# A change to a kernel

A Trainium2 kernel in raw Bass. Each change is traced through the code before it is run; then its result is given, and at the end why.

## The inputs

The reference program's inputs, by name, type and shape:

~~~text
x: float32 [50000, 128]
src: int32 [25000]
dst: int32 [25000]
edge_attr_16: float32 [25000, 16]
edge_attr_64: float32 [25000, 64]
edge_weight: float32 [25000]
L0_gnn_W1: float32 [128, 128]
L0_gnn_att_src1: float32 [4, 32]
L0_gnn_att_dst1: float32 [4, 32]
L0_gnn_W_edge1: float32 [16, 128]
L0_gnn_att_edge1: float32 [4, 32]
L0_gnn_bias1: float32 [128]
L0_gnn_W2: float32 [128, 128]
L0_gnn_att_src2: float32 [4, 32]
L0_gnn_att_dst2: float32 [4, 32]
L0_gnn_W_edge2: float32 [16, 128]
L0_gnn_att_edge2: float32 [4, 32]
L0_gnn_bias2: float32 [128]
L2_gnn_Wm1: float32 [320, 128]
L2_gnn_bm1: float32 [128]
L2_gnn_Wm2: float32 [128, 128]
L2_gnn_bm2: float32 [128]
L2_gnn_Wu1: float32 [256, 128]
L2_gnn_bu1: float32 [128]
L2_gnn_Wu2: float32 [128, 128]
L2_gnn_bu2: float32 [128]
L2_gnn_gamma: float32 [128]
L2_gnn_beta: float32 [128]
L3_gnn_fc1_w: float32 [128, 128]
L3_gnn_fc1_b: float32 [128]
L3_gnn_fc2_w: float32 [128, 128]
L3_gnn_fc2_b: float32 [128]
L3_gnn_conv_w: float32 [3, 128, 128]
~~~

## The kernel

This version passes the check below. Parts that the changes do not touch are left out, as marked.

~~~python
from contextlib import ExitStack
import concourse.bass as bass
from concourse import mybir
F32 = mybir.dt.float32
I32 = mybir.dt.int32
BF16 = mybir.dt.bfloat16
U32 = mybir.dt.uint32
ALU = mybir.AluOpType
ACT = mybir.ActivationFunctionType
AX_X = mybir.AxisListType.X
N, E, D, H = 50000, 25000, 128, 4
P = 128
CH = D // H
# ... lines 14 to 17 left out
WA = D + 2 * H
U = 14
NB = T // U
G, S = 4, 4
# ... lines 22 to 34 left out
ALPHA, THETA, GCN_LAYERS = 0.1, 0.5, 3
# ... lines 36 to 41 left out
def row(vec):
    return vec.rearrange("(a n) -> a n", a=1).to_broadcast([P, D])
def slots(t):
    return t[:, :].unsqueeze(1).to_broadcast([P, S, D])
def phase_setup(nc, net, inp):
# ... lines 47 to 49 left out
    with nc.cleanup_on_exit():
# ... lines 51 to 82 left out
        with nc.Block("setup") as block:
            @block.sync
            def _(sp):
# ... lines 86 to 127 left out
                edge_load(dst_i[:, :].unsqueeze(2), one(inp["dst"]), 1)
                edge_load(net.src[:, :].unsqueeze(2), one(inp["src"]), 1)
                edge_load(net.ew[:, :].unsqueeze(2), one(inp["edge_weight"]), 1)
# ... lines 131 to 152 left out
            def _(v):
# ... lines 154 to 169 left out
                for a in range(4):
                    for h in range(H):
                        r = slice(h * CH, (h + 1) * CH)
                        nc.vector.tensor_copy(att_blocks[r, a, h:h + 1], att[r, a:a + 1])
                link(nc.vector.tensor_copy(bm2_wide[:, :], bm2[:, :].to_broadcast([P, P])))
# ... lines 175 to 180 left out
                for i in range(2):
                    for h in range(H):
                        r = slice(h * CH, (h + 1) * CH)
# ... lines 184 to 201 left out
                for name in net.parts:
# ... lines 203 to 213 left out
                    link(nc.vector.tensor_copy(net.parts[name][:, :, :], split[:, 2:3, :].to_broadcast([P, S, D])))
                    if name == "b2":
                        link(nc.vector.tensor_copy(net.b2_wide[:, :, 0:D], split[:, 2:3, :].to_broadcast([P, 2, D])))
# ... lines 217 to 243 left out
                for j in range(2 * H):
                    link(nc.vector.tensor_tensor(prod[:, :, :], ea[:, :, :],
                                                 wae[:, j:j + 1, :].to_broadcast([P, T, KE16]), ALU.mult))
# ... lines 247 to 305 left out
def allocate(nc, net):
    sb = lambda name, shape, dt=F32: nc.alloc_sbuf_tensor(name, shape, dt)
    dram = lambda name, shape, dt=F32: nc.dram_tensor(name, shape, dt, kind="Internal").ap()
    net.w = {name: sb(f"w_{name}", [P, P]) for name in
             ("Wm1a", "Wm1b", "Wu1a", "Wm2u", "bm2u", "Wu2", "fc1", "fc2", "conv0", "conv1", "conv2", "conv_lone")}
# ... lines 311 to 313 left out
        net.w[name] = sb(f"w_{name}", [P, 1])
    for name, _ in ROW_BIASES:
        net.w[name] = sb(f"w_{name}", [P, D])
    net.parts = {name: sb(f"parts_{name}", [P, S, D], BF16) for name in ("b2", "bu2", "fc2_b", "bm1", "fc1_b_row")}
    net.b2_wide = sb("b2_wide", [P, 2, WA], BF16)
    net.ident = sb("ident", [P, P])
    net.eps = sb("eps", [P, 1])
    net.later, net.earlier, net.earlier_mask = (sb(n, [P, P]) for n in ("later", "earlier", "earlier_mask"))
    net.src, net.own_row = sb("src_cols", [P, T], I32), sb("own_row", [P, T], I32)
    net.own_idx, net.dst_idx, net.q, net.r = (sb(n, [P, T], I32) for n in
                                             ("own_idx", "dst_idx", "q", "r"))
    net.own_idx_u = sb("own_idx_u", [P, T], U32)
    net.dst, net.cont, net.ends, net.not_end, net.first, net.last, net.ew, net.dinv = (
        sb(n, [P, T]) for n in ("dst", "cont", "ends", "not_end", "first", "last", "ew", "dinv"))
    net.a_edge = sb("a_edge", [P, 2 * H, T])
    net.seg = sb("seg", [P, 2 * H + 1, T])
    net.carry = sb("carry", [P, WA])
    net.XD = dram("XD", (EP, D))
    net.J1, net.J2 = dram("J1", (EP, 5)), dram("J2", (EP, 5))
    net.TAB = dram("TAB", (R * R, 2), I32)
    net.iota_r = sb("iota_r", [P, R])
    net.ones, net.ones_b, net.above = sb("ones", [P, P]), sb("ones_b", [P, P], BF16), sb("above", [P, P], BF16)
    net.upper, net.shift = sb("upper", [P, P]), sb("shift", [P, P])
    net.s, net.home2, net.home3 = (sb(n, [P, T], I32) for n in ("s", "home2", "home3"))
    net.S = Net()
    net.S.cont, net.S.first, net.S.ew = (sb(n, [P, T]) for n in ("s_cont", "s_first", "s_ew"))
    net.S.r, net.S.q, net.S.s, net.S.own_idx = (sb(n, [P, T], I32) for n in ("s_r", "s_q", "s_s", "s_own_idx"))
    net.S.later = sb("s_later", [P, P])
    NT = N + EP
    net.first_end, net.S.first_end = sb("first_end", [P, 1], I32), sb("s_first_end", [P, 1], I32)
    net.ad, net.pself = sb("node_scores", [P, 2 * H, T]), sb("p_self", [P, H, T])
    net.T1, net.T2 = dram("T1", (N, WA)), dram("T2", (N + EP, WA))
    net.AD1, net.RG = dram("AD1", (EP, WA)), dram("RG", (EP, D + H))
    net.XHX, net.HD = dram("XHX", (N + 2 * EP, D)), dram("HD", (EP, D))
    net.C1, net.C2, net.C3 = dram("C1", (EP + 1, D)), dram("C2", (EP + 1, D)), dram("C3", (EP, D))
    net.PS, net.RM, net.CNT = dram("PS", (EP, D)), dram("RM", (EP, D)), dram("CNT", (T, P))
    net.X3D, net.X0D = dram("X3D", (EP, D)), dram("X0D", (EP, D))
    net.GT = [dram(f"GT{i}", (2 * EP, D)) for i in range(3)]
    net.RC = [dram(f"RC{i}", (EP, D)) for i in range(3)]
    net.EA64 = dram("EA64", (EP, KE64))
def owner_scan(nc, link, net, values, out):
    J = values.shape[1]
    link(nc.vector.tensor_tensor(values, values, net.ends[:, :].unsqueeze(1).to_broadcast([P, J, T]), ALU.mult))
    for j in range(J):
        last = nc.vector.tensor_tensor_scan(out[:, j, ::-1], net.not_end[:, ::-1], values[:, j, ::-1], 0.0, ALU.mult, ALU.add)
# ... lines 359 to 363 left out
        last = nc.vector.scalar_tensor_tensor(out=out[:, j, :], in0=net.last[:, :], scalar=net.carry[:, j:j + 1],
                                              in1=out[:, j, :], op0=ALU.mult, op1=ALU.add)
    link(last)
def phase_own_rows(nc, net):
    with nc.cleanup_on_exit():
        tmp, r = (nc.alloc_sbuf_tensor(n_, [P, 1, T], F32) for n_ in ("r_tmp", "r_found"))
        ps = nc.alloc_psum_tensor("rows_ps", [P, 512], F32)
        v_step, r_carried = nc.alloc_semaphore("rows_vector_step"), nc.alloc_semaphore("r_carried")
# ... lines 372 to 434 left out
def phase_tables(nc, net, packed, place, src_u, dst_u, fetch):
    with nc.cleanup_on_exit():
# ... lines 437 to 452 left out
        with nc.Block("tables") as block:
# ... lines 454 to 535 left out
            def _(act):
                act.wait_ge(ready, 1)
                for k in range(NB):
# ... lines 539 to 546 left out
                    for t_ in (d_low, d_high):
                        whole = t_[:, k % 2, :, :].rearrange("p u r -> p (u r)")
                        last = nc.scalar.activation(whole, whole, ACT.Relu, bias=1.0, scale=-1.0)
# ... lines 550 to 631 left out
        last = nc.vector.bn_stats(out[:, j:j + 2, :].rearrange("p j k -> p (j k)"), rows_[:, j:j + 2, :].rearrange("p j d -> p d j"))
# ... lines 633 to 731 left out
def take_root(c, act, net, part, i):
# ... lines 733 to 735 left out
    for g in groups:
        act.wait_ge(c.aggregated[i][g // c.per], at_value(c, it, g))
        c.nc.scalar.activation(c.std[g][:, i, :], c.stats[g][:, i, :, 2], ACT.Sqrt, bias=net.eps[:, 0:1], scale=1.0 / D).then_inc(c.rooted[i][g // c.per], 1)
# ... lines 739 to 748 left out
def turn_group(c, net, src, ps, width=D):
    for j in range(S):
        last = c.nc.tensor.transpose(ps[0:width, j * P:(j + 1) * P], src[:, j, 0:width], net.ident[:, :])
    return last
def row_product(c, srcT, weight, ps, net=None, bias=None):
# ... lines 754 to 757 left out
        last = nc.tensor.matmul(ps[:, j * P:(j + 1) * P], srcT[:, j, :], weight, start=bias is None, stop=bias is None or j == S - 1)
# ... lines 759 to 763 left out
        last = c.nc.tensor.matmul(ps[:, j * 2 * H:(j + 1) * 2 * H], srcT[:, j, :], weight, start=True, stop=True)
    return last
def gat_rows_act(c, net, act, part, rows, done, waits, store):
# ... lines 767 to 770 left out
    for g in groups:
# ... lines 772 to 774 left out
        nc.scalar.activation(rows[g][:, :, 0:D], blocks(c.psB[g]), ACT.Copy)
        nc.scalar.activation(rows[g][:, :, D:WA], c.psA[g][:, 0:S * 2 * H].rearrange("p (j d) -> p j d", j=S), ACT.Copy
# ... lines 777 to 823 left out
def phase_front(nc, net, inp, name, first, count, on_pool):
    w = net.w
    XR, TR, YR, MV = 8, 4, 7, 4
    with nc.cleanup_on_exit():
# ... lines 828 to 841 left out
        inside = lambda m: 0 <= m < count
        last_group = lambda m: first + m == NODE_GROUPS - 1
        with nc.Block(name) as block:
# ... lines 845 to 916 left out
            def _(act):
                def root(i, m):
                    if inside(m):
                        k = m % MV
                        act.wait_ge(taken[i], m + 1)
                        nc.scalar.activation(std[:, i, k, :, 0], stats[:, i, k, :, 2], ACT.Sqrt, bias=net.eps[:, 0:1], scale=1.0 / D).then_inc(rooted[i], 1)
                def rows_out(m, done, ps, rows_, outs, made):
# ... lines 924 to 926 left out
                    for k in range(2):
                        last = nc.scalar.activation(rows_[:, m % TR, 2 * k:2 * k + 2, :].rearrange(FLAT), ps[k][:, 0:2 * WA], ACT.Copy)
                    last.then_inc(made, 1)
                for n in range(count + 6):
# ... lines 931 to 946 left out
                    if inside(m):
                        act.wait_ge(inverted[1], m + 1)
                        after(act, x2_made, m, 3)
                        for j in range(S):
                            last = nc.scalar.activation(h1[:, m % 3, j, :], x2[:, m % YR, j, :], ACT.Relu, bias=nmr[:, 1, m % MV, j, :], scale=std[:, 1, m % MV, j, :])
# ... lines 952 to 985 left out
class Tail:
    STEPS = NODE_GROUPS + 7
    XR, HR, X3R, MV = 8, 3, 8, 4
    def __init__(self, nc, net, out):
        self.nc, self.net, self.out = nc, net, out
# ... lines 991 to 1010 left out
        which = [i for i in range(3) if 0 <= n - self.BEHIND[i] < NODE_GROUPS]
# ... lines 1012 to 1031 left out
        inside = lambda m: 0 <= m < NODE_GROUPS
# ... lines 1033 to 1098 left out
    def scalar_step(self, act, n):
        nc, w, ps = self.nc, self.net.w, self.ps
        inside = lambda m: 0 <= m < NODE_GROUPS
        def roots():
            now, k = self.norms(n), n % self.MV
            if now is not None:
                act.wait_ge(self.taken, n + 1)
                nc.scalar.activation(self.std[:, k, now, :, 0], self.stats[:, k, now, :, 2], ACT.Sqrt, bias=self.net.eps[:, 0:1], scale=1.0 / D
                                     ).then_inc(self.rooted, 1)
        def normed(i, m, out, rows_, func, made):
            at = m + self.BEHIND[i]
            act.wait_ge(self.inverted, at + 1)
            for j in range(S):
                last = nc.scalar.activation(out[:, j, :], rows_[:, j, :], func, bias=self.nmr[:, at % self.MV, i, j, :], scale=self.std[:, at % self.MV, i, j, :])
# ... lines 1113 to 1121 left out
        if inside(m):
            act.wait_ge(self.x0_done, m + 1)
            after(act, self.g2_made, m, 3)
            nc.scalar.activation(self.rows(self.x0T, 3, m), ps["F"][:, :], ACT.Relu, bias=w["fc1_b"][:, 0:1], scale=1.0 / X0_SCALE).then_inc(self.x0T_made, 1)
# ... lines 1126 to 1134 left out
        if inside(m):
            act.wait_ge(self.h2_turned, m + 1)
            after(act, self.u_done, m, 2)
            nc.scalar.activation(self.rows(self.h2T, 2, m), ps["T"][:, :], ACT.Copy).then_inc(self.h2T_made, 1)
# ... lines 1139 to 1149 left out
        if inside(m):
            act.wait_ge(self.h3_turned, m + 1)
            after(act, self.x0_done, m, 2)
            nc.scalar.activation(self.rows(self.h3T, 2, m), ps["T"][:, :], ACT.Copy).then_inc(self.h3T_made, 1)
    def tensor_step(self, pe, n):
        nc, net, w, ps = self.nc, self.net, self.net.w, self.ps
        inside = lambda m: 0 <= m < NODE_GROUPS
# ... lines 1157 to 1220 left out
def phase_light_and_tail(nc, net, out):
# ... lines 1222 to 1226 left out
    with nc.cleanup_on_exit():
# ... lines 1228 to 1239 left out
        with nc.Block("light_and_tail") as block:
# ... lines 1241 to 1279 left out
            def _(v):
                nc.vector.memset(zero[:, :], 0.0).then_inc(cleared, 1)
                def sums(n):
# ... lines 1283 to 1285 left out
                    nc.vector.tensor_tensor(got, got, s_.ew[:, g * S:(g + 1) * S].unsqueeze(2).to_broadcast([P, S, D]), ALU.mult).then_inc(weighed, 1)
# ... lines 1287 to 1378 left out
def phase_segments(nc, net, packed, got_s, got_d):
    s_ = net.S
    with nc.cleanup_on_exit():
        sb = lambda name, shape, dt=F32: nc.alloc_sbuf_tensor(name, shape, dt)
        tmp, ordered, got = sb("so_tmp", [P, 3, T]), sb("ordered", [P, 5, T]), sb("own_src_got", [P, 3, T], I32)
        with nc.cleanup_on_exit():
# ... lines 1385 to 1387 left out
            v_step, turned = nc.alloc_semaphore("so_v_step"), nc.alloc_semaphore("so_turned")
# ... lines 1389 to 1422 left out
        with nc.cleanup_on_exit():
            v_step = nc.alloc_semaphore("homes_step")
# ... lines 1425 to 1448 left out
def phase_own_projection(nc, net, fetch):
    w = net.w
    with nc.cleanup_on_exit():
# ... lines 1452 to 1454 left out
        with nc.Block("own_projection") as block:
# ... lines 1456 to 1476 left out
            def _(act):
                with act.Fori(0, c.iters) as it:
# ... lines 1479 to 1481 left out
                    each_group(c, act, it, [], lambda g: nc.scalar.activation(
                        net.ad[:, :, bass.ds(column_of(c, it, g), S)], c.psA[g][:, 0:S * 2 * H].rearrange("p (j k) -> p k j", j=S), ACT.Copy), "ad_made")
# ... lines 1484 to 1493 left out
def phase_attend_rows(nc, net, layer, Y, on_pool, each_group_pool):
    name = f"gat{layer + 1}"
    W_ = D + H
    w, first_layer = net.w, layer == 0
    XR, MV, OUT = 3, 4, 4
    FLAT = "p h t -> p (h t)"
    inside = lambda m: 0 <= m < NG
    rows_of = lambda table, g: table.rearrange("(p t) d -> p t d", t=T)[:, g * S:(g + 1) * S, :]
    block_of = lambda m, width: Y[:, m * S:(m + 1) * S, 0:width]
    heads = lambda rows_: rows_.rearrange("p s (h c) -> p s h c", h=H)
    with nc.cleanup_on_exit():
# ... lines 1505 to 1509 left out
        xh, inv = sb("xh", [P, XR, S, WA]), sb("inv", [P, 2, S, H])
# ... lines 1511 to 1514 left out
        step, t_step, a_step, weighed, chain, carried = (sem(n_) for n_ in ("v_step", "t_step", "a_step", "weighed", "chain", "carried"))
        raw_out = [sem(f"raw_out{k}") for k in range(OUT)]
        xh_in = [sem(f"xh_in{k}") for k in range(XR)]
        den_made, inv_made, self_made, num_made, gat_made = (sem(n_) for n_ in ("den_made", "inv_made", "self_made", "num_made", "gat_made"))
        copied, fetched, fixed, fix_made, placed, spared = (sem(n_) for n_ in ("copied", "fetched", "fixed", "fix_made", "placed", "spared"))
        if first_layer:
# ... lines 1521 to 1535 left out
        xh_table = (lambda m: rows_of(net.AD1, m)) if first_layer else (lambda m: rows_of(net.T2[N:N + EP, :], m))
        value = {}
        with nc.Block(name) as block:
            @block.gpsimd
            def _(pool):
                nc.gpsimd.tensor_copy(at[:, :], net.first_end[:, :]).then_inc(copied, 1)
                on_pool(pool, xh2_done if first_layer else None)
                for m in range(NG):
                    each_group_pool(pool, m)
                    if not first_layer:
# ... lines 1546 to 1553 left out
                if first_layer:
# ... lines 1555 to 1579 left out
            def _(sp):
                def load_xh(m):
                    if inside(m):
                        after(sp, num_made, m, XR)
                        sp.dma_start(xh[:, m % XR, :, :], xh_table(m)).then_inc(xh_in[m % XR], 16)
                def load_xd(m):
                    if inside(m) and not first_layer:
# ... lines 1587 to 1596 left out
                for n in range(NG + 8):
# ... lines 1598 to 1603 left out
                    if first_layer:
# ... lines 1605 to 1613 left out
                        m = n - 5
                        if inside(m):
                            sp.wait_ge(o_made, m + 1)
                            sp.dma_start(rows_of(net.XHX[N:N + EP, :], m), block_of(m, D)).then_inc(xhx_out[m % OUT], 16)
                for outs in ((raw_out, t2_out) if first_layer else (raw_out, hd_out, xhx_out)):
                    for k in range(len(outs)):
                        sp.wait_ge(outs[k], 16 * slots_used(len(outs), k))
            @block.vector
            def _(v):
                steps = [0]
                def link(ins):
                    steps[0] += 1
                    ins.then_inc(step, 1)
                    v.wait_ge(step, steps[0])
                nc.vector.tensor_scalar(at_n[:, :], net.first_end[:, :], float(N), None, ALU.add).then_inc(copied, 1)
                link(nc.vector.tensor_copy(own[:, :, :], net.ad[:, H:2 * H, :]))
                owner_scan(nc, link, net, own[:, :, :], of_owner)
                value["scores"] = steps[0]
                v.wait_ge(t_step, 1)
                owner_carry(nc, link, net, psF[:, 136:136 + H], of_owner)
                a_edge, seg = net.a_edge[:, layer * H:(layer + 1) * H, :], net.seg[:, layer * H:(layer + 1) * H, :]
                link(nc.vector.tensor_tensor(of_owner[:, :, :], of_owner[:, :, :], a_edge, ALU.add))
                link(nc.vector.tensor_tensor(own[:, :, :], net.ad[:, 0:H, :], net.ad[:, H:2 * H, :], ALU.add))
                link(nc.vector.tensor_tensor(own[:, :, :], own[:, :, :], seg, ALU.add))
                link(nc.vector.scalar_tensor_tensor(out=own[:, :, :], in0=own[:, :, :], scalar=NEG_SLOPE, in1=own[:, :, :], op0=ALU.mult, op1=ALU.max))
                scores_in = Y[:, :, D:W_].rearrange("p t h -> p h t")
                link(nc.vector.tensor_tensor(alpha[:, :, :], scores_in, of_owner[:, :, :], ALU.add))
                link(nc.vector.scalar_tensor_tensor(out=alpha[:, :, :], in0=alpha[:, :, :], scalar=NEG_SLOPE, in1=alpha[:, :, :], op0=ALU.mult, op1=ALU.max))
                link(nc.vector.tensor_scalar(mask[:, :], net.cont[:, :], -1.0, BIG, ALU.add, ALU.mult))
                for h in range(H):
                    last = nc.vector.tensor_tensor_scan(m_[:, h, :], mask[:, :], alpha[:, h, :], 0.0, ALU.add, ALU.max)
                link(last)
                for h in range(H):
                    last = nc.vector.tensor_scalar(diag[:, h, :], net.ident[:, :], m_[:, h, T - 1:T], None, ALU.mult)
                link(last)
                value["maxima"] = steps[0]
                v.wait_ge(t_step, 2)
                for h in range(H):
                    last = nc.vector.tensor_tensor(diag[:, h, :], psT[0][:, h * P:(h + 1) * P], net.earlier[:, :], ALU.mult)
                link(last)
                link(nc.vector.tensor_tensor(diag[:, :, :], diag[:, :, :], net.earlier_mask[:, :].unsqueeze(1).to_broadcast([P, H, P]), ALU.add))
                link(nc.vector.tensor_reduce(cm[:, :], diag[:, :, :], AX_X, ALU.max))
                link(nc.vector.tensor_scalar(mask[:, :], net.first[:, :], -1.0, BIG, ALU.add, ALU.mult))
                for h in range(H):
                    last = nc.vector.scalar_tensor_tensor(out=m_[:, h, :], in0=mask[:, :], scalar=cm[:, h:h + 1], in1=m_[:, h, :], op0=ALU.add, op1=ALU.max)
                link(last)
                link(nc.vector.tensor_tensor(m_[:, :, :], m_[:, :, :], own[:, :, :], ALU.max))
                link(nc.vector.tensor_tensor(own[:, :, :], own[:, :, :], m_[:, :, :], ALU.subtract))
                value["own"] = steps[0]
                owner_scan(nc, link, net, m_[:, :, :], of_owner)
                value["max"] = steps[0]
                v.wait_ge(t_step, 3)
                owner_carry(nc, link, net, psF[:, 140:140 + H], of_owner)
                link(nc.vector.tensor_tensor(alpha[:, :, :], alpha[:, :, :], of_owner[:, :, :], ALU.subtract))
                value["alpha"] = steps[0]
                one_of_first(nc, link, net, mask)
                v.wait_ge(a_step, 2)
                link(nc.vector.tensor_copy(scores_in, alpha[:, :, :]))
                link(nc.vector.tensor_tensor(own[:, :, :], net.pself[:, :, :], mask[:, :].unsqueeze(1).to_broadcast([P, H, T]), ALU.mult))
                nc.vector.tensor_reduce(p_at[:, :], own[:, :, :], AX_X, ALU.add).then_inc(spared, 1)
                def sums(n):
                    rows_ = heads(block_of(n, D))
                    nc.vector.tensor_tensor(rows_, rows_, alpha[:, :, n * S:(n + 1) * S].rearrange("p h t -> p t h").unsqueeze(3).to_broadcast([P, S, H, CH]),
                                            ALU.mult).then_inc(weighed, 1)
                    v.wait_ge(weighed, n + 1)
                    for j in range(S):
                        c = n * S + j
                        if c == 0:
                            continue
                        if c >= 2:
                            v.wait_ge(chain, c - 1)
                        nc.vector.scalar_tensor_tensor(out=Y[:, c, 0:W_], in0=Y[:, c - 1, 0:W_], scalar=net.cont[:, c:c + 1], in1=Y[:, c, 0:W_],
                                                       op0=ALU.mult, op1=ALU.add).then_inc(chain, 1)
                def rows(m):
                    of_self = net.pself[:, :, m * S:(m + 1) * S].rearrange("p h s -> p s h")
                    got, mine = block_of(m, D), xh[:, m % XR, :, 0:D]
                    v.wait_ge(raw_out[m % OUT], 16 * (m // OUT + 1))
                    v.wait_ge(chain, min((m + 1) * S, T - 1))
                    if m == NG - 1:
                        v.wait_ge(carried, 1)
# ... lines 1694 to 1700 stand in the diff
                    nc.vector.tensor_tensor(got, got, mine, ALU.add).then_inc(num_made, 1)
                    v.wait_ge(num_made, m + 1)
                    v.wait_ge(inv_made, m + 1)
                    nc.vector.tensor_tensor(heads(got), heads(got), inv[:, m % 2, :, :].unsqueeze(3).to_broadcast([P, S, H, CH]), ALU.mult).then_inc(gat_made, 1)
                def norm(m):
                    k, got = m % MV, block_of(m, D)
                    v.wait_ge(xd_in[m % len(spare)], 16 * (m // len(spare) + 1))
                    v.wait_ge(gat_made, m + 1)
                    nc.vector.tensor_tensor(got, got, spare[m % len(spare)], ALU.add).then_inc(x1_made, 1)
                    v.wait_ge(x1_made, m + 1)
                    after(v, scaled, m, MV)
                    pair_statistics(nc, stats[:, k, :, :], got).then_inc(taken, 1)
                def invert(m):
                    k = m % MV
                    v.wait_ge(rooted, m + 1)
                    nc.vector.reciprocal(std[:, k, :, 0], std[:, k, :, 0]).then_inc(summed, 1)
                    v.wait_ge(summed, m + 1)
                    nc.vector.scalar_tensor_tensor(out=nmr[:, k, :, 0], in0=stats[:, k, :, 1], scalar=-1.0, in1=std[:, k, :, 0],
                                                   op0=ALU.mult, op1=ALU.mult).then_inc(inverted, 1)
                for n in range(NG + 4):
                    if inside(n):
                        sums(n)
                    if inside(n - 2):
                        rows(n - 2)
                        if not first_layer:
                            norm(n - 2)
                    if not first_layer and inside(n - 3):
                        invert(n - 3)
                fixes = [0]
                def fix(ins):
                    fixes[0] += 1
                    ins.then_inc(fixed, 1)
                    v.wait_ge(fixed, fixes[0])
                v.wait_ge(fetched, 32 if first_layer else 48)
                v.wait_ge(carried, 1)
                fix(nc.vector.tensor_tensor(fix_row[:, :], fix_row[:, :], psF[:, 0:W_], ALU.add))
                fix(nc.vector.scalar_tensor_tensor(out=fix_inv[:, :], in0=fix_row[:, D:W_], scalar=1e-16, in1=p_at[:, :], op0=ALU.add, op1=ALU.add))
                fix(nc.vector.reciprocal(fix_inv[:, :], fix_inv[:, :]))
                by_head = lambda t: t[:, 0:D].rearrange("p (h c) -> p h c", h=H)
                fix(nc.vector.tensor_tensor(by_head(fix_xh), by_head(fix_xh), p_at[:, :].unsqueeze(2).to_broadcast([P, H, CH]), ALU.mult))
                fix(nc.vector.tensor_tensor(fix_row[:, 0:D], fix_row[:, 0:D], fix_xh[:, 0:D], ALU.add))
                fix(nc.vector.tensor_tensor(by_head(fix_row), by_head(fix_row), fix_inv[:, :].unsqueeze(2).to_broadcast([P, H, CH]), ALU.mult))
                if first_layer:
                    value["fix"] = fixes[0]
                    v.wait_ge(t2_made, NG)
                    fix(nc.vector.tensor_scalar(own[:, 0, :], mask[:, :], -1.0, 1.0, ALU.mult, ALU.add))
                    fix(nc.vector.tensor_tensor(net.ad[:, :, :], net.ad[:, :, :], own[:, 0:1, :].to_broadcast([P, 2 * H, T]), ALU.mult))
                    v.wait_ge(fix_ready, 1)
                    for k in range(2 * H):
                        last = nc.vector.scalar_tensor_tensor(out=net.ad[:, k, :], in0=mask[:, :], scalar=fix_out[:, D + k:D + k + 1], in1=net.ad[:, k, :],
                                                              op0=ALU.mult, op1=ALU.add)
                    fix(last)
                else:
                    fix(nc.vector.tensor_tensor(fix_row[:, 0:D], fix_row[:, 0:D], fix_xd[:, :], ALU.add))
                    fix(nc.vector.bn_stats(f_stats[:, :], fix_row[:, 0:D]))
                    nc.vector.bn_aggr(f_mv[:, :], f_stats[:, :]).then_inc(fix_taken, 1)
                    v.wait_ge(fix_rooted, 1)
                    fix(nc.vector.reciprocal(f_std[:, :], f_std[:, :]))
                    nc.vector.scalar_tensor_tensor(out=f_nmr[:, :], in0=f_mv[:, 0:1], scalar=-1.0, in1=f_std[:, :], op0=ALU.mult, op1=ALU.mult).then_inc(fix_inverted, 1)
                    v.wait_ge(fix_h1_made, 1)
                    nc.vector.tensor_tensor(fix_xh[:, 0:D], fix_row[:, 0:D], fix_out[:, 0:D], ALU.add).then_inc(fix_ready, 1)
            @block.scalar
            def _(act):
                act.wait_ge(step, value["own"])
                nc.scalar.activation(net.pself[:, :, :], own[:, :, :], ACT.Exp).then_inc(a_step, 1)
                act.wait_ge(step, value["alpha"])
                nc.scalar.activation(alpha[:, :, :], alpha[:, :, :], ACT.Exp).then_inc(a_step, 1)
                if first_layer:
                    def table_rows(m):
                        act.wait_ge(xh2_done, m + 1)
                        scores_ = psS[m % 2][:, 0:S * 2 * H].rearrange("p (j k) -> p j k", j=S)
                        nc.scalar.activation(block_of(m, D), blocks(psB[m % 2]), ACT.Copy)
                        nc.scalar.activation(Y[:, m * S:(m + 1) * S, D:WA], scores_, ACT.Copy)
                        nc.scalar.activation(net.ad[:, :, m * S:(m + 1) * S], scores_.rearrange("p j k -> p k j"), ACT.Copy).then_inc(t2_made, 1)
                    for n in range(NG + 1):
                        if inside(n):
                            act.wait_ge(turned, n + 1)
                            after(act, xh2_done, n, 2)
                            nc.scalar.activation(hT[n % 2].rearrange("p j d -> p (j d)"), psT[n % 2][:, :], ACT.Relu, bias=w["b1"][:, 0:1]).then_inc(h1T_made, 1)
                        if inside(n - 1):
                            table_rows(n - 1)
                    act.wait_ge(fix_turned, 1)
                    nc.scalar.activation(fix_hT[:, 0:P], psF[:, 144:144 + P], ACT.Relu, bias=w["b1"][:, 0:1]).then_inc(fix_hT_made, 1)
# ... lines 1784 to 1794 stand in the diff
                            for j in range(S):
                                last = nc.scalar.activation(spare[m % len(spare)][:, j, :], Y[:, m * S + j, 0:D], ACT.Relu,
                                                            bias=nmr[:, m % MV, j, :], scale=std[:, m % MV, j, :])
                            last.then_inc(h1_made, 1)
                            act.wait_ge(h1_made, m + 1)
                            act.sem_inc(scaled, 1)
                    act.wait_ge(fix_taken, 1)
                    nc.scalar.activation(f_std[:, :], f_mv[:, 1:2], ACT.Sqrt, bias=net.eps[:, 0:1]).then_inc(fix_rooted, 1)
                    act.wait_ge(fix_inverted, 1)
                    nc.scalar.activation(fix_out[:, 0:D], fix_row[:, 0:D], ACT.Relu, bias=f_nmr[:, 0:1], scale=f_std[:, 0:1]).then_inc(fix_h1_made, 1)
            @block.tensor
            def _(pe):
                pe.wait_ge(step, value["scores"])
                nc.tensor.matmul(psF[:, 136:136 + H], net.earlier[:, :], of_owner[:, :, 0], start=True, stop=True).then_inc(t_step, 1)
                pe.wait_ge(step, value["maxima"])
                nc.tensor.matmul(psT[0][:, :], net.ones[:, :], diag[:, :, :].rearrange("p h q -> p (h q)"), start=True, stop=True).then_inc(t_step, 1)
                pe.wait_ge(step, value["max"])
                nc.tensor.matmul(psF[:, 140:140 + H], net.earlier[:, :], of_owner[:, :, 0], start=True, stop=True).then_inc(t_step, 1)
                def carry():
                    pe.wait_ge(chain, T - 1)
                    nc.tensor.matmul(psF[:, 0:W_], net.later[:, :], Y[:, T - 1, 0:W_], start=True, stop=True).then_inc(carried, 1)
                if not first_layer:
                    carry()
                    return
                for n in range(NG + 1):
                    if n == NG - 1:
                        carry()
                    if inside(n):
                        pe.wait_ge(gat_made, n + 1)
                        after(pe, h1T_made, n, 2)
                        for j in range(S):
                            last = nc.tensor.transpose(psT[n % 2][:, j * P:(j + 1) * P], Y[:, n * S + j, 0:D], net.ident[:, :])
                        last.then_inc(turned, 1)
                    m = n - 1
                    if inside(m):
                        pe.wait_ge(h1T_made, m + 1)
                        after(pe, t2_made, m, 2)
                        row_product(None, hT[m % 2], w["W2"][:, 0:D], psB[m % 2], net, "b2")
                        for j in range(S):
                            last = nc.tensor.matmul(psS[m % 2][:, j * 2 * H:(j + 1) * 2 * H], hT[m % 2][:, j, :], w["W2"][:, D:WA], start=True, stop=True)
                        last.then_inc(xh2_done, 1)
                pe.wait_ge(fixed, value["fix"])
                nc.tensor.transpose(psF[:, 144:144 + P], fix_row[:, 0:D], net.ident[:, :]).then_inc(fix_turned, 1)
                pe.wait_ge(fix_hT_made, 1)
                nc.tensor.matmul(psF[:, 272:272 + WA], net.ones_b[:, :], net.b2_wide[:, 0, :], start=True, stop=False)
                nc.tensor.matmul(psF[:, 272:272 + WA], fix_hT[:, 0:P], w["W2"][:, :], start=False, stop=True).then_inc(fix_xh2_done, 1)
def phase_source_rows(nc, net, out):
    w, s_ = net.w, net.S
    XR, CR, SR, HR, X3R, OUT, MV = 6, 3, 4, 3, 9, 3, 4
    STEPS = NG + 9
    FLAT = "p j d -> p (j d)"
    rows_of = lambda table, g: table.rearrange("(p t) d -> p t d", t=T)[:, g * S:(g + 1) * S, :]
    inside = lambda m: 0 <= m < NG
    with nc.cleanup_on_exit():
        sb = lambda n_, shape, dt=F32: nc.alloc_sbuf_tensor(f"source_{n_}", shape, dt)
        sem = lambda n_: nc.alloc_semaphore(f"source_{n_}")
        ring = lambda n_, k: sb(n_, [P, k, S, D])
        X, xs, c1, c2, c3 = ring("x", XR), ring("xs", SR), ring("c1", CR), ring("c2", CR), ring("c3", CR)
        h2, y, x3, yn, h3 = ring("h2", HR), ring("y", 3), ring("x3", X3R), ring("yn", 2), ring("h3", 2)
        h2T, uT, h3T, x0T, g1T, g2T, x3T = ring("h2T", 2), ring("uT", 2), ring("h3T", 2), ring("x0T", 3), ring("g1T", 2), ring("g2T", 2), ring("x3T", 2)
        p, r0, r1, r2 = ring("p", OUT), ring("r0", OUT), ring("r1", OUT), ring("r2", OUT)
        stats, std, nmr = (sb(n_, [P, 3, MV, S, k]) for n_, k in (("stats", 3), ("std", 1), ("nmr", 1)))
        q_u, own_u = sb("q_u", [P, T], U32), sb("own_u", [P, T], U32)
        ps = {n_: nc.alloc_psum_tensor(f"source_ps{n_}", [P, 512], F32) for n_ in ("T", "U", "Y", "F", "C1", "C2", "O", "R")}
        xs_in, scattered = [sem(f"xs_in{k}") for k in range(SR)], [sem(f"scattered{k}") for k in range(X3R)]
        c1_in, c2_in, c3_in = ([sem(f"{n_}_in{k}") for k in range(CR)] for n_ in ("c1", "c2", "c3"))
        x2_out = [sem(f"x2_out{k}") for k in range(XR)]
        p_out, r0_out, r1_out, r2_out = ([sem(f"{n_}_out{k}") for k in range(OUT)] for n_ in ("p", "r0", "r1", "r2"))
        taken, rooted, summed, inverted, scaled = ([sem(f"{n_}{k}") for k in range(3)] for n_ in ("taken", "rooted", "summed", "inverted", "scaled"))
        copied, a_made, b_made, x2_made, h2_made, h2_turned, h2T_made, p_done, p_made = (sem(n_) for n_ in (
            "copied", "a_made", "b_made", "x2_made", "h2_made", "h2_turned", "h2T_made", "p_done", "p_made"))
        u_done, uT_made, upd_done, y_made, yn_made, xb_made, gy_made, x3_made = (sem(n_) for n_ in (
            "u_done", "uT_made", "upd_done", "y_made", "yn_made", "xb_made", "gy_made", "x3_made"))
        h3_made, h3_turned, h3T_made, x0_done, x0T_made, x0_turned, r0_made = (sem(n_) for n_ in (
            "h3_made", "h3_turned", "h3T_made", "x0_done", "x0T_made", "x0_turned", "r0_made"))
        c1_done, g1_made, r1_done, r1_made, c2_done, g2_made, r2_done, r2_made = (sem(n_) for n_ in (
            "c1_done", "g1_made", "r1_done", "r1_made", "c2_done", "g2_made", "r2_done", "r2_made"))
        c3_done, x3T_made, o_done, o_made = (sem(n_) for n_ in ("c3_done", "x3T_made", "o_done", "o_made"))
        at = lambda t, k, m: t[:, m % k, :, :].rearrange(FLAT)
        with nc.Block("source_rows") as block:
# ... lines 1875 to 2004 left out
            def _(act):
                def root(i, m):
                    if inside(m):
                        k = m % MV
                        act.wait_ge(taken[i], m + 1)
                        nc.scalar.activation(std[:, i, k, :, 0], stats[:, i, k, :, 2], ACT.Sqrt, bias=net.eps[:, 0:1], scale=1.0 / D).then_inc(rooted[i], 1)
                def normed(i, m, out_, rows_, func, made):
                    act.wait_ge(inverted[i], m + 1)
                    for j in range(S):
                        last = nc.scalar.activation(out_[:, j, :], rows_[:, j, :], func, bias=nmr[:, i, m % MV, j, :], scale=std[:, i, m % MV, j, :])
# ... lines 2015 to 2020 left out
                for n in range(STEPS):
# ... lines 2022 to 2027 left out
                    if inside(m):
# ... lines 2029 to 2032 left out
                        nc.scalar.activation(at(x0T, 3, m), ps["F"][:, :], ACT.Relu, bias=w["fc1_b"][:, 0:1], scale=1.0 / X0_SCALE).then_inc(x0T_made, 1)
# ... lines 2034 to 2039 left out
                    if inside(m):
                        act.wait_ge(p_done, m + 1)
                        stored(p_out, m)
                        nc.scalar.activation(at(p, OUT, m), ps["R"][:, :], ACT.Copy).then_inc(p_made, 1)
# ... lines 2044 to 2053 left out
                    if inside(m):
# ... lines 2055 to 2057 left out
                        nc.scalar.activation(at(h2T, 2, m), ps["T"][:, :], ACT.Copy).then_inc(h2T_made, 1)
                    m = n - 5
                    if inside(m):
                        act.wait_ge(x0_turned, m + 1)
                        stored(r0_out, m)
                        nc.scalar.activation(at(r0, OUT, m), ps["R"][:, :], ACT.Copy, scale=X0_SCALE).then_inc(r0_made, 1)
# ... lines 2064 to 2078 left out
                    if inside(m):
                        act.wait_ge(h3_turned, m + 1)
                        after(act, x0_done, m, 2)
                        nc.scalar.activation(at(h3T, 2, m), ps["T"][:, :], ACT.Copy).then_inc(h3T_made, 1)
# ... lines 2083 to 2162 left out
def phase_messages(nc, net):
    w = net.w
    FIX = NG
    XR, PR, RING, KEEP, MV = 11, 6, 3, 7, 4
    wide = lambda m: 1 if m == FIX else S
    rows = lambda table, n: table[0:EP, :].rearrange("(p t) d -> p t d", t=T)[:, n * S:(n + 1) * S, :]
    with nc.cleanup_on_exit():
# ... lines 2170 to 2198 left out
        with nc.Block("messages") as block:
# ... lines 2200 to 2264 left out
            def _(v):
# ... lines 2266 to 2318 left out
                def new_rows(m):
                    W, k = wide(m), m % RING
                    beta, gamma = (net.w[n_][:, :].unsqueeze(1).to_broadcast([P, W, D]) for n_ in ("beta", "gamma"))
# ... lines 2322 to 2331 left out
                def table_rows(m):
# ... lines 2333 to 2337 left out
                    nc.vector.scalar_tensor_tensor(out=g0[:, k, 0:W, :], in0=x0[:, k, 0:W, :], scalar=X0_SCALE, in1=dinv.unsqueeze(2).to_broadcast([P, W, D]),
# ... lines 2339 to 2361 left out
            def _(act):
                act.wait_ge(cnt_turned, 1)
                nc.scalar.activation(cnt_cols[:, :, :].rearrange("t h p -> t (h p)"), ps["u"][0:T // 2, 0:2 * P], ACT.Copy).then_inc(cnt_copied, 1)
                def root(i, m):
                    if 0 <= m <= FIX:
                        W, k = wide(m), m % MV
                        act.wait_ge(taken[i], m + 1)
                        nc.scalar.activation(std[:, i, k, 0:W, 0], stats[:, i, k, 0:W, 2], ACT.Sqrt, bias=net.eps[:, 0:1], scale=1.0 if m == FIX else 1.0 / D).then_inc(rooted[i], 1)
                def normed(i, m, out, source, func, made):
                    act.wait_ge(inverted[i], m + 1)
                    for j in range(wide(m)):
                        ins = nc.scalar.activation(out(m, j), source(m, j), func, bias=nmr[:, i, m % MV, j, :], scale=std[:, i, m % MV, j, :])
# ... lines 2374 to 2376 left out
                def evict(m, out, source, made, func=ACT.Copy, parts=P, **kw):
                    W = wide(m)
                    nc.scalar.activation(out[0:parts, m % out.shape[1], 0:W, :].rearrange(FLAT), source[0:parts, 0:W * P], func, **kw).then_inc(made, 1)
                for n in range(FIX + 8):
# ... lines 2381 to 2420 left out
                    if 0 <= m <= FIX:
# ... lines 2422 to 2425 left out
                        evict(m, x0, ps["x0"], x0_made, ACT.Relu, scale=1.0 / X0_SCALE)
# ... lines 2427 to 2521 left out
def phase_gcn_layer(nc, net, i, out, kept):
    w = net.w
    name = f"gcn{i}"
    first_layer, last_layer = i == 0, i == GCN_LAYERS - 1
# ... lines 2526 to 2529 left out
    with nc.cleanup_on_exit():
# ... lines 2531 to 2543 left out
        if first_layer:
# ... lines 2545 to 2552 left out
        with nc.Block(name) as block:
            @block.gpsimd
            def _(pool):
                if first_layer:
# ... lines 2557 to 2566 left out
                for n in range(NG):
# ... lines 2568 to 2573 left out
                    if first_layer and n == RING:
# ... lines 2575 to 2602 left out
            def _(sp):
                if first_layer:
# ... lines 2605 to 2608 left out
                for n in range(NG + 5):
                    if n < NG:
# ... lines 2611 to 2614 left out
                        if first_layer and n % (CHUNK // S) == 0 and n // (CHUNK // S) + 1 < T // CHUNK:
# ... lines 2616 to 2633 left out
            def _(v):
                if first_layer:
# ... lines 2636 to 2650 left out
                for n in range(NG + 1):
# ... lines 2652 to 2654 left out
                    if m >= 0:
# ... lines 2656 to 2658 left out
                        if first_layer:
# ... lines 2660 to 2685 left out
                if first_layer:
# ... lines 2687 to 2694 left out
            def _(act):
                def project(m):
# ... lines 2697 to 2704 left out
                    for j in range(S):
                        ins = nc.scalar.activation(o[:, m % O, j, :], psB[m % 2][:, j * P:(j + 1) * P], ACT.Relu, scale=net.dinv[:, m * S + j:m * S + j + 1])
                    ins.then_inc(o_made, 1)
                for n in range(NG + 1):
                    if n < NG:
# ... lines 2710 to 2712 left out
                        nc.scalar.activation(hT[:, n % 2, :, :].rearrange("p j d -> p (j d)"), psA[n % 2][:, :], ACT.Copy).then_inc(hT_made, 1)
# ... lines 2714 to 2716 left out
                nc.scalar.activation(fix_hT[:, :], psF[:, P:2 * P], ACT.Copy).then_inc(fix_hT_made, 1)
# ... lines 2718 to 2720 left out
                else:
                    nc.scalar.activation(fix_o[:, :], psF[:, 2 * P:3 * P], ACT.Relu, scale=kept["dinv_at"][:, 0:1]).then_inc(fix_o_made, 1)
# ... lines 2723 to 2768 left out
    net = Net()
    net.nc = nc
# ... lines 2771 to 2792 left out
~~~

## The check

Each version is built for the chip and then run in the instruction-level simulator with its race detector on. The run must end, and the outputs must be finite and agree with the reference within bounds. A version can fail by a data race, a semaphore race, a deadlock, NaN or inf, wrong values, a read of memory that it has not written, or a refusal by the build. The simulator fills memory that was never written with NaN and refuses most reads of bytes that still belong to an earlier tile.

## Change 1, to the kernel above

~~~diff
--- before.py
+++ after.py
@@ -1694,7 +1694,8 @@
                     nc.vector.scalar_tensor_tensor(out=inv[:, m % 2, :, :], in0=Y[:, m * S:(m + 1) * S, D:W_], scalar=1e-16, in1=of_self,
                                                    op0=ALU.add, op1=ALU.add).then_inc(den_made, 1)
                     v.wait_ge(xh_in[m % XR], 16 * (m // XR + 1))
-                    nc.vector.tensor_tensor(heads(mine), heads(mine), of_self.unsqueeze(3).to_broadcast([P, S, H, CH]), ALU.mult).then_inc(self_made, 1)
+                    if first_layer:
+                        nc.vector.tensor_tensor(heads(mine), heads(mine), of_self.unsqueeze(3).to_broadcast([P, S, H, CH]), ALU.mult).then_inc(self_made, 1)
                     v.wait_ge(den_made, m + 1)
                     nc.vector.reciprocal(inv[:, m % 2, :, :], inv[:, m % 2, :, :]).then_inc(inv_made, 1)
                     v.wait_ge(self_made, m + 1)
@@ -1784,11 +1785,21 @@
                     act.wait_ge(fix_xh2_done, 1)
                     nc.scalar.activation(fix_out[:, :], psF[:, 272:272 + WA], ACT.Copy).then_inc(fix_ready, 1)
                 else:
+                    def weigh_own(m):
+                        act.wait_ge(xh_in[m % XR], 16 * (m // XR + 1))
+                        for j in range(S):
+                            for h in range(H):
+                                mine = xh[:, m % XR, j, h * CH:(h + 1) * CH]
+                                last = nc.scalar.activation(mine, mine, ACT.Copy, scale=net.pself[:, h, m * S + j:m * S + j + 1])
+                        last.then_inc(self_made, 1)
+                    weigh_own(0)
                     for n in range(NG + 1):
                         m = n
                         if inside(m):
                             act.wait_ge(taken, m + 1)
                             nc.scalar.activation(std[:, m % MV, :, 0], stats[:, m % MV, :, 2], ACT.Sqrt, bias=net.eps[:, 0:1], scale=1.0 / D).then_inc(rooted, 1)
+                        if inside(n + 1):
+                            weigh_own(n + 1)
                         m = n - 1
                         if inside(m):
                             act.wait_ge(inverted, m + 1)
~~~

### Trace

1. The diff, hunk by hunk.
 - Vector `rows(m)`: the multiply of `mine` (`xh[:, m % XR, :, 0:D]`) by `of_self`, with its `self_made` increment, now runs only for `first_layer`. The waits on `xh_in`, `den_made` and `self_made` stay.
 - Scalar, not `first_layer`: new `weigh_own(m)` waits `xh_in[m % XR]`, runs S*H = 16 in-place activations with a `[P, 1]` scale from `net.pself`, and increments `self_made` once.
 - `weigh_own(0)` precedes the loop. `weigh_own(n + 1)` sits after the Sqrt of group n and before the Relu of group n-1.

2. Count of `self_made`. In layer 0 the vector line still increments it once per group and the scalar `else` branch is not emitted. In layer 1 only `last.then_inc(self_made, 1)` does, once per m, with m = 0 and then 1 to NG-1 through `if inside(n + 1)`. The total is NG in both cases, so `v.wait_ge(self_made, m + 1)` is met at the last group. There is one incrementing engine per layer. The Trainium skill's PSUM page says the ScalarE queue is strict FIFO; the printed Relu loop likewise puts one increment on the last of several activations.

3. Shapes and legality. `mine` is [128, 32] fp32 in SBUF, and h = 0..3 covers columns 0 to 127 for each j = 0..3. That is exactly `xh[..., 0:D]`. The scale for column m*S + j and head h matches `of_self`, which is `pself[:, h, m*S + j]`. For m = 0 the columns are 0..3; for m = NG-1 they end at the last group's four. The ScalarE page allows scale as a `[128,1]` pointer operand. `ACT.Copy` with a pointer scale does not occur in the printed code; Relu with a pointer scale and Copy with a constant scale do. Input and output are the same elements, so there is no partial overlap.

4. Can the slot of `xh` be overwritten under the scalar engine? XR = 3, so group 3 reuses slot 0. `load_xh(3)` runs `after(sp, num_made, m, XR)`, so it needs the add of group 0. That add follows `v.wait_ge(self_made, 1)`, which follows the scalar writes. The chain is scalar write, `self_made`, vector add, `num_made`, load, and it holds for every m. For `xh_in[0]` the next +16 can start only after group 0's add, hence after both engines have passed their wait for 16. No mixed increments arise.

5. Is there a cycle of waits?
 - Scalar: `weigh_own(0)` gives `self_made` 1. At n=0 it waits `taken` 1.
 - Vector at its step 2 runs `rows(0)` with `self_made` 1 present, then `norm(0)`, giving `taken` 1.
 - Scalar roots group 0, then `weigh_own(1)` waits `xh_in[1]`, whose load needs no `num_made`.
 - Scalar n=1 waits `taken` 2; vector step 3 runs `rows(1)` with `self_made` 2, then `norm(1)`, then `invert(0)`, which needs `rooted` 1, already given.
 - Scalar roots group 1, runs `weigh_own(2)`, then waits `inverted` 1, given.
 - Middle, n=10: `weigh_own(11)` needs the load that needs `num_made` 9. `taken` 11 has already passed, so the add of group 8 is long done.
 - Group 4's `after(v, scaled, m, MV)` needs the Relu of group 0, at scalar n=1, before `taken` 5 is wanted.
 - Last: at n = NG-1, `inside(NG)` is false, nothing is added, and the remaining Relus run.
 The sync queue's place for `load_xh` (1598 to 1603) is left out. The printed store for n-5 lags far behind, so no printed line closes a cycle.

6. Who writes `net.pself` before `weigh_own(0)` reads it? The first scalar instruction: `nc.scalar.activation(net.pself[:, :, :], own[:, :, :], ACT.Exp).then_inc(a_step, 1)`. The new reader is on the same engine. Does that order it? The old reader was the vector engine, after `v.wait_ge(a_step, 2)`. That wait guarded every use of `pself`, and it does not move with the work.

7. The scalar queue in layer 1 is now: wait `step` "own"; Exp to `pself`; wait `step` "alpha"; Exp of `alpha`; wait `xh_in[0]` >= 16; Copy with scale `pself[:, 0, 0:1]`. The wait on "alpha" is met by vector instructions from "own" to "alpha". Those wait on `t_step` 3, which comes from the tensor engine, which waits only on `step`. None of them waits on `a_step`: `v.wait_ge(a_step, 2)` comes after `value["alpha"]`. So this wait proves nothing about completion of the Exp.

8. Does `xh_in[0]` prove it? `load_xh(0)` has one printed guard, `after(sp, num_made, 0, XR)`, and for m = 0 no earlier group uses the slot. The source `T2` belongs to earlier phases. Nothing printed ties this load to `a_step` or `spared`. Lines 1587 to 1596 and 1598 to 1603 are left out, so an earlier sync wait on `spared` cannot be read either way. The printed lines leave the read unordered.

9. Is queue order enough? The Vector page measures the hazard and names ScalarE too: an accumulator output used as the next op's `scale` operand is read stale without a semaphore. It adds that one intervening DVE op removed staleness in that test. Here the Exp of `alpha` intervenes, so on silicon the value may well be fresh; that is timing and no dependency. FIFO issue does not give a wait on completion. The printed code pays for such edges on one engine: `v.wait_ge(weighed, n + 1)` right after its own increment, `v.wait_ge(chain, c - 1)` for the previous row, and `act.wait_ge(h1_made, m + 1)` after its own Relus. `weigh_own(0)` has no such wait.

10. Later trips. `weigh_own(1)` comes after `act.wait_ge(taken, 1)`. That follows vector work after `v.wait_ge(a_step, 2)`, so `pself` is complete there. All later groups are covered the same way. Only group 0's sixteen reads, columns 0 to 3, are exposed.

11. Weighing. Counts, slot reuse, values and wait order close. The remaining fault is the read of `net.pself` in `weigh_own(0)` against the Exp two instructions earlier on the scalar engine, with no wait on `a_step` between. A race detector that needs a semaphore for a read after write on one engine reports it whatever the timing. The uncertainty is the unprinted sync lines before `load_xh(0)`. The forecast is a data race on `pself` in the second attention layer.

Verdict before the run: it fails with a data race (chance of passing: 35 in 100).

### Result

The version failed with a data race.

~~~text
RaceCondition: Single-core race (core 0)
READ(p_self) without proper synchronization with prior op WRITE(p_self) which is Activation instruction #2058, but this READ is only synchronized with Activation instructions through #2057.
Prior Instruction I-22071 : ACT Activation wait:S[gat2_v_step]>=21 out=[dt.float32@p_self_set:[[784, 128], [1, 784]]] in=[dt.float32@gat2_own_set:[[784, 128], [1, 784]], 0, 1, 0] func=ActivationFunctionType.Exp  update:S[gat2_a_step]++1
Current Instruction I-22075 : ACT Activation wait:S[gat2_xh_in0]>=16 out=[dt.float32@gat2_xh_set:[[1632, 128], [1, 32]]] in=[dt.float32@gat2_xh_set:[[1632, 128], [1, 32]], 0, dt.float32@p_self_set:[[784, 128], [1, 1]], 0] func=ActivationFunctionType.Copy 
~~~

## Trying a fix

Steps 6 to 11 found it. Prior instruction I-22071, Activation #2058, is the Exp writing `p_self`; current instruction I-22075 is the first Copy of `weigh_own(0)`, synchronized only through #2057. The repair must supply a wait on `a_step` before it; 2 counts both Exps.

~~~diff
--- before.py
+++ after.py
@@ -1793,4 +1793,5 @@
                                 last = nc.scalar.activation(mine, mine, ACT.Copy, scale=net.pself[:, h, m * S + j:m * S + j + 1])
                         last.then_inc(self_made, 1)
+                    act.wait_ge(a_step, 2)
                     weigh_own(0)
                     for n in range(NG + 1):
~~~

Both increments of `a_step` come from activations already issued, and neither needs anything behind the new wait, so it ends and the Exp into `net.pself` is complete before any group's Copy reads it. Waiting for 2 leaves no uncounted increment. No semaphore total changes. The remaining risk is a second fault that the first hid, such as a wait cycle through the left-out sync lines that place `load_xh`; the printed waits leave slack, so a pass is likely. Chance of passing: 86 in 100.

The patched version passed the check.

The pass confirms that a wait on `a_step` ahead of `weigh_own(0)` closes the race, and the check found no wait cycle or second fault behind it; the patched version was not run on a chip. It cures the fault by a completion wait and keeps the whole change. Waiting for 2 also takes in the Exp of `alpha`, which the Copies do not read. The word "must" before the patch is too strong: a wait on `spared`, whose increment follows the vector engine's wait for `a_step` 2, would order the read too.

## Why change 1 failed

On the scalar engine queue order alone does not prove an earlier write complete before a later instruction reads it: the message shows that the check applies this rule on this engine. Before the change the printed readers of `net.pself` were on the vector engine, behind `v.wait_ge(a_step, 2)`. The Trainium skill's VectorE page measured a stale read of a ScalarE accumulator output as the next op's `scale`; here another Exp lies between, so harm on a chip is unclear.

The trace in hindsight. Steps 6 to 8 decided it, and they hold: the reader moved to the scalar engine, its guard did not, and neither "alpha" nor `xh_in[0]` proves the first Exp done. Step 10's limit, only group 0 exposed, follows from the printed waits on `taken`; the patched version does not test it, since its wait stands before every group's reads.

Step 8 rested on left-out sync lines; the message settles that they give no ordering for this read. Step 3's doubt, Copy with a pointer scale, is settled for build and simulator by the patched version's pass, and so is step 5's doubt about the unprinted place of `load_xh`. The trace named no second fault, and none showed.

To carry over. When work moves to the engine that produced one of its operands, check that a wait or an explicit drain on this engine, ahead of the new read, proves the producer complete, for instance a wait on the producer's semaphore or through a chain such as `taken` for the later groups. A wait on the former reader counts only through such a chain, and queue order alone does not.
